# A change to a kernel

A Trainium2 kernel in raw Bass. Each change is traced through the code before it is run; then its result is given, and at the end why.

## The inputs

From the reference program:

~~~python
kernel_name = 'mk_xattn_ffn_d1_seqx_r8_6baa46'
~~~

The reference program's inputs, by name, type and shape:

~~~text
x: float32 [8, 256, 128]
ctx_1024: float32 [8, 256, 128]
L0_xattn_Wq: float32 [128, 128]
L0_xattn_bq: float32 [128]
L0_xattn_Wk: float32 [128, 128]
L0_xattn_bk: float32 [128]
L0_xattn_Wv: float32 [128, 128]
L0_xattn_bv: float32 [128]
L0_xattn_Wo: float32 [128, 128]
L0_xattn_bo: float32 [128]
L0_ffn_Wr: float32 [128, 8]
L0_ffn_br: float32 [8]
L0_ffn_W1: float32 [8, 128, 256]
L0_ffn_b1: float32 [8, 256]
L0_ffn_W2: float32 [8, 256, 128]
L0_ffn_b2: float32 [8, 128]
~~~

## The kernel

This version passes the check below. Parts that the changes do not touch are left out, as marked.

~~~python
import concourse.bass as bass
from concourse import mybir
from contextlib import ExitStack
F32 = mybir.dt.float32
F32R = mybir.dt.float32r
U32 = mybir.dt.uint32
ALU = mybir.AluOpType
ACT = mybir.ActivationFunctionType
AX = mybir.AxisListType
B, S, D = 8, 256, 128
H, DK = 16, 8
E, DF = 8, 256
P = 128
NT = S // P
TILES = E * DF // P
HG = 8
SHIFT_ROW = 4 * DK
EPS = 1e-5
EXP_SCALE = float(DK) ** -0.5
P_BUFS = 8
G_BUFS = 8
W2_LAG = 4
SLOTS = 16
LAG_A, LAG_M, LAG_B, LAG_C, LAG_D = 0, 1, 2, 3, 4
STEPS = B + LAG_D
MISC = {"heads": 1, "ctxT": 2, "wo": 3, "inT": 5, "x2T": 6, "router": 7, "qk": 8, "cwT": 10,
        "shift0": 11, "v": 12}
LN1_STATS, LN1_OUT, LN2_OUT, QK_LO = 2, 4, 5, 9
VALUES = {5: (0, 0), 7: (0, 1), 8: (1, 0), 9: (1, 1), 12: (2, 0), 13: (2, 1)}
MISC_LAG = {"shift1": LAG_M, "heads": LAG_C, "ctxT": LAG_C, "wo": LAG_C, "inT": LAG_A, "qk": LAG_A,
            "x2T": LAG_C, "router": LAG_C, "v": LAG_M, "shift0": LAG_M, "cwT": LAG_C}
BIAS2_SLOT = 8
SETUP_STEP = 1
LOADS_QK, LOADS_V, LOADS_W2, LOADS_TAIL = 4, 2, 3, 4
PARTS_DMAS = 8
ROUTE_CHAIN = 8
class Batch:
    def __init__(self, t, c):
        self.t, self.c = t, c
        self.n = 2 * t + c
        self.par = c % 2
    def back(self, lag):
        return Batch(self.t, self.c - lag)
    def live(self):
        return not isinstance(self.n, int) or 0 <= self.n < B
def stack_dmas(n):
    return PARTS_DMAS * n + (max(n - 2, 0) if isinstance(n, int) else n - 2)
def m_turn(n):
    return 3 if isinstance(n, int) and n + LAG_M < LAG_D else 1
def head_of(n):
    g, j, c = n // HG, n // 4 % 2, n % 4
    return g * HG + c * 2 + j
def wait_alone(eng, semaphore, value):
    if not isinstance(value, int):
        value = eng.to_reg(value)
        eng.wait_ge(semaphore, 1)
    eng.wait_ge(semaphore, value)
def steps(eng, one_step):
    first, last = LAG_D, B
    for c in range(first):
        one_step(Batch(0, c))
    with eng.Fori(first // 2, last // 2) as t:
        one_step(Batch(t, 0))
        one_step(Batch(t, 1))
    for c in range(last, STEPS):
        one_step(Batch(0, c))
def xattn_moe(nc, x, ctx_in, Wq, bq, Wk, bk, Wv, bv, Wo, bo, Wr, br, W1, b1, W2, b2, out):
    es = ExitStack()
    with es:
        def sb(name, shape, dt=F32):
            return es.enter_context(nc.sbuf_tensor(name, shape, dt))
        def ps(name, shape):
            return es.enter_context(nc.psum_tensor(name, shape, F32))
        def sem(name):
            return es.enter_context(nc.semaphore(name))
        x_all = sb("x_all", [P, B * NT, D])
        c_cur = sb("c_cur", [P, 2, NT, D])
        xn = sb("xn", [P, 2, NT, D])
        inT = sb("inT", [P, 2, 2, S])
        q_hi = sb("q_hi", [P, 2, S], F32R)
        q_lo = sb("q_lo", [P, 2, S], F32R)
        k_hi = sb("k_hi", [P, 2, S], F32R)
        k_lo = sb("k_lo", [P, 2, S], F32R)
        Qs = [sb(f"Qs{n}", [P, H, S], F32R) for n in range(2)]
        Ks = [sb(f"Ks{n}", [P, H, S], F32R) for n in range(2)]
        v_pad = sb("v_pad", [P, 2, NT, H, 32])
        negm = sb("negm", [P, 2, NT, H])
# ... lines 88 to 96 left out
        mv = sb("mv", [P, 2, NT, 2])
        rstd = sb("rstd", [P, 2, NT])
        var_eps = sb("var_eps", [P, 2, NT])
        x2n = sb("x2n", [P, NT, D])
# ... lines 101 to 117 left out
        g_t = sb("g_t", [P, G_BUFS, S])
# ... lines 119 to 128 left out
        wv = sb("wv", [P, D])
        wo = sb("wo", [P, D])
        wr = sb("wr", [P, E])
        bq_c = sb("bq_c", [P, 1])
        bk_c = sb("bk_c", [P, 1])
        bv_b = sb("bv_b", [P, 1, D])
        bo_b = sb("bo_b", [P, 1, D])
        br_b = sb("br_b", [P, 1, E])
        w1_hi = sb("w1_hi", [P, TILES, P], F32R)
        w1_lo = sb("w1_lo", [P, TILES, P], F32R)
        w2_hi = sb("w2_hi", [P, TILES, P], F32R)
        w2_lo = sb("w2_lo", [P, TILES, P], F32R)
        w1_in, w2_in = (cw_b[:, n, :, :].rearrange("p e s -> p (e s)").rearrange("p (n d) -> p n d", d=P)
                        for n in range(2))
        b1_in = sb("b1_in", [P, TILES])
        b1_neg = sb("b1_neg", [P, TILES])
        b1_cols = sb("b1_cols", [P, TILES, E])
        b2_in = sb("b2_in", [E, D])
        bias2 = sb("bias2", [E, D])
        s_bank = [ps(f"s_bank{n}", [P, NT, S]) for n in range(2)]
        m_bank = ps("m_bank", [P, NT, S])
        o_bank = ps("o_bank", [P, 2, S])
        z_bank = [ps(f"z_bank{n}", [P, 512]) for n in range(2)]
        y_bank = ps("y_bank", [P, 512])
        misc = ps("misc", [P, 512])
        cw_dram = nc.dram_tensor("cw_scratch", (2, E, S), F32, kind="Internal").ap()
# ... lines 155 to 158 left out
        wv_loaded = sem("wv_loaded")
        wtail_loaded = sem("wtail_loaded")
        w1_loaded = sem("w1_loaded")
        w2_loaded = sem("w2_loaded")
        const_ready = sem("const_ready")
        ident_step = sem("ident_step")
        w_hi_ready = sem("w_hi_ready")
        w_lo_ready = sem("w_lo_ready")
        q_rows_ready = sem("q_rows_ready")
        k_zero = sem("k_zero")
        k_rows_ready = sem("k_rows_ready")
# ... lines 170 to 172 left out
        b1_cols_ready = sem("b1_cols_ready")
        bias2_ready = sem("bias2_ready")
        setup_bias2 = sem("setup_bias2")
# ... lines 176 to 178 left out
        rstd_ready = [sem("ln1_rstd_ready"), sem("ln2_rstd_ready")]
        xn_ready = sem("xn_ready")
        xbo_ready = sem("xbo_ready")
        inT_ps = sem("inT_ps")
        inT_ready = sem("inT_ready")
        qk_ps = sem("qk_ps")
        qk_hi_ready = sem("qk_hi_ready")
        qk_lo_ready = sem("qk_lo_ready")
        v_ps = sem("v_ps")
        v_ready = sem("v_ready")
        stacked = [sem("stacked0"), sem("stacked1")]
        m_ready = sem("m_ready")
        negm_ready = sem("negm_ready")
# ... lines 192 to 207 left out
        x2n_ready = sem("x2n_ready")
# ... lines 209 to 222 left out
        g_ready = sem("g_ready")
# ... lines 224 to 231 left out
        def m_scores(b, h):
            if m_turn(b.n) == 1:
                return m_bank[:, :, :]
            n = (H * b.n + h) % m_turn(b.n)
            return m_bank[:, :, :] if n == 0 else z_bank[n - 1][:, :].rearrange("p (t s) -> p t s", t=NT)
        @block.sync
        def _(sp):
            sp.dma_start(x_all[:, 0:NT, :], x[:, 0:NT, :]).then_inc(x0_loaded, 16)
            sp.dma_start(c_cur[:, 0, :, :], ctx_in[:, 0:NT, :]).then_inc(c_loaded, 16)
            sp.dma_start(wq[:, :], Wq).then_inc(wqk_loaded, 16)
            sp.dma_start(wk[:, :], Wk).then_inc(wqk_loaded, 16)
            sp.dma_start(bq_c[:, :], bq).then_inc(wqk_loaded, 16)
            sp.dma_start(bk_c[:, :], bk).then_inc(wqk_loaded, 16)
            sp.dma_start(x_all[:, NT:, :], x[:, NT:, :]).then_inc(x_loaded, 16)
            def later_loads():
                sp.dma_start(wv[:, :], Wv).then_inc(wv_loaded, 16)
                sp.dma_start(bv_b[:, 0, :], bv.broadcast_to([P, D])).then_inc(wv_loaded, 16)
                sp.dma_start(bo_b[:, 0, :], bo.broadcast_to([P, D])).then_inc(wtail_loaded, 16)
                sp.dma_start(br_b[:, 0, :], br.broadcast_to([P, E])).then_inc(wtail_loaded, 16)
                sp.dma_start(wo[:, :], Wo).then_inc(wtail_loaded, 16)
                sp.dma_start(wr[:, :], Wr).then_inc(wtail_loaded, 16)
                sp.dma_start(w1_in, W1).then_inc(w1_loaded, 16)
                sp.dma_start(w2_in, W2).then_inc(w2_loaded, 16)
                sp.dma_start(b1_in[:, :], b1).then_inc(w2_loaded, 16)
                sp.dma_start(b2_in[:, :], b2).then_inc(w2_loaded, 16)
            def stack(b, g, bb):
                heads = slice(HG * g, HG * (g + 1))
                rows = slice(64 * g, 64 * g + 64)
                parts, scores = 2 * b.n + 2, H * bb.n + HG * (g + 1)
                if not isinstance(b.n, int):
                    parts, scores = sp.to_reg(parts), sp.to_reg(scores)
                sp.wait_ge(qk_lo_ready, parts)
                if bb.live():
                    sp.wait_ge(s_ready, scores)
                if isinstance(b.n, int) and b.n < 2:
                    sp.wait_ge(q_rows_ready, 2 * b.n + g + 1)
                    sp.wait_ge(k_rows_ready, 2 * b.n + g + 1)
                for r, (q, k) in enumerate(((q_hi, k_hi), (q_hi, k_lo), (q_lo, k_hi), (q_lo, k_lo))):
                    part = slice(DK * r, DK * (r + 1))
                    sp.dma_start(Qs[b.par][part, heads, :].bitcast(F32), q[rows, b.par, :].bitcast(F32))\
                      .then_inc(stacked[g], 16)
                    sp.dma_start(Ks[b.par][part, heads, :].bitcast(F32), k[rows, b.par, :].bitcast(F32))\
                      .then_inc(stacked[g], 16)
                if not isinstance(b.n, int) or b.n >= 2:
                    sp.dma_start(Qs[b.par][SHIFT_ROW:SHIFT_ROW + 2, heads, :].bitcast(F32), zero_rows[:, :])\
                      .then_inc(stacked[g], 16)
            def shift(b, g):
                heads = slice(HG * g, HG * (g + 1))
                sp.wait_ge(shift_ready[g], b.n + 1)
                sp.dma_start(Qs[b.par][SHIFT_ROW:SHIFT_ROW + 2, heads, :].bitcast(F32),
                             shift_rows[:, g, :].bitcast(F32)).then_inc(shifts_in[g], 16)
            def one_step(i):
                a, m, bb, cc, dd = (i.back(lag) for lag in (LAG_A, LAG_M, LAG_B, LAG_C, LAG_D))
                if a.live() and not (isinstance(a.n, int) and a.n == 0):
                    sp.dma_start(c_cur[:, a.par, :, :], ctx_in[:, bass.ds(NT * a.n, NT), :])\
                      .then_inc(c_loaded, 16)
                if a.live():
                    stack(a, 0, bb)
                if isinstance(i.n, int) and i.n == 0:
                    stack(a, 1, bb)
                    later_loads()
                if m.live():
                    shift(m, 0)
                if a.live() and not (isinstance(i.n, int) and i.n == 0):
                    stack(a, 1, bb)
                if m.live():
                    shift(m, 1)
                if dd.live():
                    wait_alone(sp, out_ready, dd.n + 2)
                    sp.dma_start(out[:, bass.ds(NT * dd.n, NT), :],
                                 x_all[:, bass.ds(NT * dd.n, NT), :]).then_inc(stored, 16)
# ... lines 303 to 305 left out
        def _(pool):
# ... lines 307 to 311 left out
            pool.memset(eps[:, :], EPS)
            for e in range(E):
                last = pool.memset(expert_no[:, e:e + 1], float(e))
            last.then_inc(const_ready, 1)
            def query_rows(n):
                for g in range(2):
                    pool.memset(Qs[n][:, HG * g:HG * (g + 1), :].bitcast(F32), 0.0).then_inc(q_rows_ready, 1)
            def inverse_root(b, ln):
                pool.wait_ge(aggr_ready[ln], NT * b.n + NT)
                pool.tensor_tensor(var_eps[:, ln, :], mv[:, ln, :, 1], eps[:, :], ALU.add)\
                    .then_inc(vareps_ready[ln], 1)
                pool.wait_ge(vareps_ready[ln], b.n + 1)
                pool.tensor_tensor(rstd[:, ln, :], var_eps[:, ln, :], half[:, :], ALU.pow)\
                    .then_inc(rstd_ready[ln], 1)
            def one_step(i):
                a, cc, dd = (i.back(lag) for lag in (LAG_A, LAG_C, LAG_D))
                if isinstance(i.n, int) and i.n == 0:
                    inverse_root(a, 0)
                    query_rows(0)
                if isinstance(i.n, int) and i.n == 0:
                    query_rows(1)
                    pool.memset(zero_rows[:, :], 0.0)
                    pool.memset(b1_cols[:, :, :], 0.0).then_inc(const_ready, 1)
                for s in range(SLOTS):
                    if dd.live():
                        pool.wait_ge(g_hi_ready, TILES * dd.n + s + 1)
                        pool.tensor_tensor(g_lo[:, s % G_BUFS, :], g_t[:, s % G_BUFS, :],
                                           g_hi[:, s % G_BUFS, :].bitcast(F32), ALU.subtract)\
                            .then_inc(g_lo_ready, 1)
                    if s == LN1_STATS and a.live() and not (isinstance(a.n, int) and a.n == 0):
                        inverse_root(a, 0)
                    if s == MISC["wo"] and cc.live():
                        inverse_root(cc, 1)
                    if s == LN1_OUT + 1 and a.live():
                        pool.wait_ge(wtail_loaded, 16 * LOADS_TAIL)
                        pool.wait_ge(xn_ready, NT * a.n + NT)
                        xb = x_all[:, bass.ds(NT * a.n, NT), :]
                        pool.tensor_tensor(xb, xb, bo_b[:, :, :].broadcast_to([P, NT, D]), ALU.add)\
                            .then_inc(xbo_ready, 1)
                    if s == MISC["x2T"] and cc.live():
                        pool.wait_ge(x2T_copy, 2 * cc.n + 2)
                        pool.tensor_tensor(x2T_lo[:, cc.par, :], x2T[:, :], x2T_hi[:, cc.par, :].bitcast(F32),
                                           ALU.subtract).then_inc(x2T_ready, 1)
                if isinstance(i.n, int) and i.n == SETUP_STEP:
                    pool.wait_ge(w2_loaded, 16 * LOADS_W2)
                    pool.wait_ge(const_ready, 2)
                    for e in range(E):
                        last = pool.tensor_copy(b1_cols[:, 2 * e:2 * e + 2, e], b1_in[:, 2 * e:2 * e + 2])
                    last.then_inc(b1_cols_ready, 1)
                    for k, (w_lo, w_in, w_hi) in enumerate(((w1_lo, w1_in, w1_hi), (w2_lo, w2_in, w2_hi))):
                        pool.wait_ge(w_hi_ready, k + 1)
                        if k == 1:
                            pool.wait_ge(setup_bias2, 1)
                        pool.tensor_tensor(w_lo[:, :, :], w_in, w_hi[:, :, :].bitcast(F32), ALU.subtract)\
                            .then_inc(w_lo_ready, 1)
            pool.wait_ge(const_ready, 1)
            steps(pool, one_step)
        @block.scalar
        def _(act):
            def take_shift(b, g):
                act.wait_ge(shift_ps[g], b.n + 1)
                act.activation(shift_rows[:, g, :], misc[0:2 * HG, 0:S], ACT.Copy).then_inc(shift_ready[g], 1)
            def one_step(i):
                a, m, bb, cc, dd = (i.back(lag) for lag in (LAG_A, LAG_M, LAG_B, LAG_C, LAG_D))
# ... lines 376 to 380 left out
                for s in range(SLOTS):
# ... lines 382 to 388 left out
                    if dd.live():
                        act.wait_ge(g_ready, TILES * dd.n + s + 1)
                        act.activation(g_hi[:, s % G_BUFS, :], g_t[:, s % G_BUFS, :], ACT.Copy)\
                           .then_inc(g_hi_ready, 1)
                    if s == MISC["ctxT"] and cc.live():
                        act.wait_ge(ctxT_ps, cc.n + 1)
                        act.activation(ctxT[:, :], misc[:, 0:S], ACT.Copy).then_inc(ctxT_ready, 1)
                    if s == MISC["inT"] and a.live():
                        act.wait_ge(inT_ps, a.n + 1)
                        act.activation(inT[:, a.par, :, :], misc[:, :].rearrange("p (w t) -> p w t", w=2),
                                       ACT.Copy).then_inc(inT_ready, 1)
                    if s == MISC["qk"] and a.live():
                        act.wait_ge(qk_ps, a.n + 1)
                        act.activation(q_hi[:, a.par, :], misc[:, 0:S], ACT.Identity, bias=bq_c[:, :])\
                           .then_inc(qk_hi_ready, 1)
                        act.activation(k_hi[:, a.par, :], misc[:, S:2 * S], ACT.Identity, bias=bk_c[:, :])\
                           .then_inc(qk_hi_ready, 1)
                    if s == MISC["x2T"] and cc.live():
                        act.wait_ge(x2T_ps, cc.n + 1)
                        act.activation(x2T[:, :], misc[:, 0:S], ACT.Copy).then_inc(x2T_copy, 1)
                        act.activation(x2T_hi[:, cc.par, :], misc[:, 0:S], ACT.Copy).then_inc(x2T_copy, 1)
                    if s == MISC["router"] + 1 and cc.live():
                        act.wait_ge(shifted_ready, cc.n + 1)
# ... lines 412 to 437 left out
        def _(dve):
            def key_rows(n):
                for g in range(2):
                    heads = slice(HG * g, HG * (g + 1))
                    dve.memset(Ks[n][:, heads, :].bitcast(F32), 0.0).then_inc(k_zero, 1)
                    dve.wait_ge(k_zero, 2 * n + g + 1)
                    dve.memset(Ks[n][SHIFT_ROW:SHIFT_ROW + 2, heads, :].bitcast(F32), 1.0)\
                       .then_inc(k_rows_ready, 1)
            dve.memset(empty_turn[:, :], 0.0).then_inc(out_ready, 1)
            def statistics(b, ln, src):
                for t in range(NT):
                    last = dve.bn_stats(stats[:, ln, t, :], src(t))
                last.then_inc(stat_ready[ln], 1)
                wait_alone(dve, stat_ready[ln], b.n + 1)
                for t in range(NT):
                    dve.bn_aggr(mv[:, ln, t, :], stats[:, ln, t, :]).then_inc(aggr_ready[ln], 1)
            def normalise(b, ln, src, dst, done):
                dve.wait_ge(rstd_ready[ln], b.n + 1)
                for t in range(NT):
                    dve.tensor_scalar(dst(t), src(t), mv[:, ln, t, 0:1], rstd[:, ln, t:t + 1],
                                      ALU.subtract, ALU.mult).then_inc(done, 1)
            def split_maxima(b, g):
                whole = negm[:, b.par, :, HG * g:HG * (g + 1)]
                wait_alone(dve, negm_ready, H * b.n + HG * (g + 1))
                dve.tensor_copy(negm_parts[:, g, :, 0, :], whole).then_inc(parts_hi[g], 1)
                dve.wait_ge(parts_hi[g], b.n + 1)
                dve.tensor_tensor(negm_parts[:, g, :, 1, :], whole, negm_parts[:, g, :, 0, :].bitcast(F32),
                                  ALU.subtract).then_inc(parts_ready[g], 1)
            def x_tile(b):
                return lambda t: x_all[:, bass.ds(NT * b.n + t, 1), :]
            def x_batch(b):
                return x_all[:, bass.ds(NT * b.n, NT), :]
            links = [0]
            def link(b, ins):
                links[0] += 1
                ins.then_inc(route_step, 1)
                dve.wait_ge(route_step, ROUTE_CHAIN * b.n + links[0])
            def rank(b):
                links[0] = 0
                dve.wait_ge(router_ps, b.n + 1)
                dve.tensor_tensor(logits[:, :, :], misc[:, 0:NT * E].rearrange("p (t e) -> p t e", t=NT),
                                  br_b[:, :, :].broadcast_to([P, NT, E]), ALU.add).then_inc(logits_ready, 1)
                wait_alone(dve, logits_ready, b.n + 1)
                dve.max(out=top[:, 0, :], in_=logits[:, 0, :])
                link(b, dve.max(out=top[:, 1, :], in_=logits[:, 1, :]))
                dve.tensor_tensor(shifted[:, :, :], logits[:, :, :], top[:, :, 0:1].broadcast_to([P, NT, E]),
                                  ALU.subtract).then_inc(shifted_ready, 1)
                dve.max_index(top_i[:, 0, :], top[:, 0, :], logits[:, 0, :])
                link(b, dve.max_index(top_i[:, 1, :], top[:, 1, :], logits[:, 1, :]))
                link(b, dve.tensor_copy(top_f[:, :, :], top_i[:, :, :]))
# ... lines 488 to 502 left out
            def one_step(i):
                a, m, bb, cc, dd = (i.back(lag) for lag in (LAG_A, LAG_M, LAG_B, LAG_C, LAG_D))
                static = isinstance(i.n, int)
                for s in range(SLOTS):
                    if dd.live():
                        dve.wait_ge(z_ready, TILES * dd.n + s + 1)
                        if s == 0:
                            dve.wait_ge(cw_b_ready, 16 * dd.n + 16)
                        dve.scalar_tensor_tensor(g_t[:, s % G_BUFS, :], z_bank[s % 2][:, 0:S], b1_neg[:, s:s + 1],
                                                 cw_b[:, dd.par, s // 2, :], op0=ALU.max, op1=ALU.mult)\
                           .then_inc(g_ready, 1)
                    if m.live():
                        dve.wait_ge(m_ready, H * m.n + s + 1)
                        dve.tensor_reduce(negm[:, m.par, :, s], m_scores(m, s), AX.X, ALU.max, negate=True)\
                           .then_inc(negm_ready, 1)
                        if s % HG == HG - 1:
                            split_maxima(m, s // HG)
# ... lines 520 to 525 left out
                    if s == MISC["heads"] and cc.live():
# ... lines 527 to 530 left out
                        dve.tensor_tensor(ctxn[:, :, :, :], heads[:, :, :, 0:DK],
                                          rden[:, :, :].rearrange("p t (h o) -> p t h o", o=1)
                                          .broadcast_to([P, NT, H, DK]), ALU.mult).then_inc(ctxn_ready, 1)
                    if s == LN1_OUT and a.live():
                        normalise(a, 0, x_tile(a), lambda t: xn[:, a.par, t, :], xn_ready)
                        if static and i.n == 0:
                            key_rows(0)
# ... lines 538 to 544 left out
                    if s == LN2_OUT and cc.live():
                        normalise(cc, 1, x_tile(cc), lambda t: x2n[:, t, :], x2n_ready)
                    if s == QK_LO and a.live():
                        dve.wait_ge(qk_hi_ready, 2 * a.n + 2)
                        for n, (w_c, hi, lo) in enumerate(((bq_c, q_hi, q_lo), (bk_c, k_hi, k_lo))):
                            dve.scalar_tensor_tensor(lo[:, a.par, :], misc[:, n * S:(n + 1) * S], w_c[:, :],
                                                     hi[:, a.par, :].bitcast(F32), op0=ALU.add,
                                                     op1=ALU.subtract).then_inc(qk_lo_ready, 1)
# ... lines 553 to 583 left out
                if static and i.n == SETUP_STEP:
                    dve.wait_ge(setup_bias2, 1)
                    dve.tensor_tensor(bias2[:, :], misc[0:E, 0:D], b2_in[:, :], ALU.add).then_inc(bias2_ready, 1)
            steps(dve, one_step)
        @block.tensor
        def _(pe):
            taken = {"shift1": lambda b: (shift_ready[1], b.n + 1), "heads": lambda b: (ctxn_ready, b.n + 1),
                     "ctxT": lambda b: (ctxT_ready, b.n + 1), "wo": lambda b: (x2_ready, b.n + 1),
                     "inT": lambda b: (inT_ready, b.n + 1), "qk": lambda b: (qk_lo_ready, 2 * b.n + 2),
# ... lines 593 to 596 left out
            def bank_taken():
                if last_use[0]:
                    name, b = last_use[0]
                    pe.wait_ge(*(taken[name](b) if name in taken else b))
            def transpose(dst, src):
                return pe.transpose(dst, src, ident[0:src.shape[0], 0:src.shape[0]])
# ... lines 603 to 668 left out
            def hidden(b, n, m):
                if n == 0:
                    pe.wait_ge(x2T_ready, b.n + 1)
                    pe.wait_ge(w_lo_ready, 2)
                    if m.live():
                        pe.wait_ge(negm_ready, H * m.n)
                if n >= 2:
                    pe.wait_ge(g_ready, TILES * b.n + n - 1)
                z = z_bank[n % 2][:, 0:S]
                for k, (w, xT) in enumerate(((w1_hi, x2T_hi), (w1_hi, x2T_lo), (w1_lo, x2T_hi))):
                    last = pe.matmul(z, w[:, n, :], xT[:, b.par, :], start=k == 0, stop=k == 2)
                last.then_inc(z_ready, 1)
            def down(b, n):
                pe.wait_ge(g_lo_ready, TILES * b.n + n + 1)
                if n == 0:
                    pe.wait_ge(out_ready, b.n + 1)
                for k, (w, g) in enumerate(((w2_lo, g_hi), (w2_hi, g_hi), (w2_hi, g_lo))):
                    last = pe.matmul(y_bank[:, 0:S], w[:, n, :], g[:, n % G_BUFS, :],
                                     start=n == 0 and k == 0, stop=n == TILES - 1 and k == 2)
                if n == TILES - 1:
                    last.then_inc(y_ready, 1)
# ... lines 690 to 705 left out
            def one_step(i):
# ... lines 707 to 709 left out
                for s in range(SLOTS):
# ... lines 711 to 720 left out
                    if dd.live():
# ... lines 722 to 724 left out
                        if s == BIAS2_SLOT:
                            pe.wait_ge(cwT_ready, dd.n + 1)
                            pe.wait_ge(bias2_ready, 1)
                            pe.matmul(y_bank[:, 0:S], bias2[:, :], cwT[:, dd.par, :], start=False, stop=False)
                    if m.live():
                        if s % HG == 0:
                            pe.wait_ge(stacked[s // HG], 16 * stack_dmas(m.n + 1))
                        ahead = m_turn(m.n) - 1
                        if not isinstance(m.n, int) or H * m.n + s > ahead:
                            pe.wait_ge(negm_ready, H * m.n + s - ahead)
                        scores = m_scores(m, s)
# ... lines 736 to 739 left out
                    for name, slot in MISC.items():
# ... lines 741 to 762 left out
                if isinstance(i.n, int) and i.n == SETUP_STEP:
                    bank_taken()
                    pe.wait_ge(b1_cols_ready, 1)
                    for n in range(TILES):
                        last = pe.matmul(misc[0:E, 0:D], b1_cols[:, n, :], w2_in[:, n, :], start=n == 0,
                                         stop=n == TILES - 1)
                    last.then_inc(setup_bias2, 1)
                    last_use[0] = ("setup", (bias2_ready, 1))
            pe.wait_ge(ident_step, 2)
            steps(pe, one_step)
_INS = ['x', 'ctx_1024', 'L0_xattn_Wq', 'L0_xattn_bq', 'L0_xattn_Wk', 'L0_xattn_bk', 'L0_xattn_Wv', 'L0_xattn_bv',
# ... lines 774 to 789 left out
def kernel(**inputs):
# ... lines 791 to 796 left out
    for name in _INS:
        a = _np.ascontiguousarray(_laid_out(name, _np.asarray(inputs[name])))
        arrays[f"in_{name}_dram"] = a
        args.append(nc.dram_tensor(f"in_{name}_dram", a.shape, _mybir.dt.from_np(a.dtype), kind="ExternalInput").ap())
    args.append(nc.dram_tensor("out_0_dram", (P, B * NT, D), F32, kind="ExternalOutput").ap())
# ... lines 802 to 806 left out
~~~

## The check

Each version is built for the chip and then run in the instruction-level simulator with its race detector on. The run must end, and the outputs must be finite and agree with the reference within bounds. A version can fail by a data race, a semaphore race, a deadlock, NaN or inf, wrong values, a read of memory that it has not written, or a refusal by the build. The simulator fills memory that was never written with NaN and refuses most reads of bytes that still belong to an earlier tile.

## Change 1, to the kernel above

~~~diff
--- before.py
+++ after.py
@@ -18,7 +18,7 @@
 EPS = 1e-5
 EXP_SCALE = float(DK) ** -0.5
 P_BUFS = 8
-G_BUFS = 8
+G_BUFS = 4
 W2_LAG = 4
 SLOTS = 16
 LAG_A, LAG_M, LAG_B, LAG_C, LAG_D = 0, 1, 2, 3, 4
@@ -30,7 +30,7 @@
 MISC_LAG = {"shift1": LAG_M, "heads": LAG_C, "ctxT": LAG_C, "wo": LAG_C, "inT": LAG_A, "qk": LAG_A,
             "x2T": LAG_C, "router": LAG_C, "v": LAG_M, "shift0": LAG_M, "cwT": LAG_C}
 BIAS2_SLOT = 8
-SETUP_STEP = 1
+SETUP_STEP, BIAS_FROM = 1, 12
 LOADS_QK, LOADS_V, LOADS_W2, LOADS_TAIL = 4, 2, 3, 4
 PARTS_DMAS = 8
 ROUTE_CHAIN = 8
@@ -45,8 +45,6 @@
         return not isinstance(self.n, int) or 0 <= self.n < B
 def stack_dmas(n):
     return PARTS_DMAS * n + (max(n - 2, 0) if isinstance(n, int) else n - 2)
-def m_turn(n):
-    return 3 if isinstance(n, int) and n + LAG_M < LAG_D else 1
 def head_of(n):
     g, j, c = n // HG, n // 4 % 2, n % 4
     return g * HG + c * 2 + j
@@ -77,6 +75,8 @@
         c_cur = sb("c_cur", [P, 2, NT, D])
         xn = sb("xn", [P, 2, NT, D])
         inT = sb("inT", [P, 2, 2, S])
+        q_whole = sb("q_whole", [P, S])
+        k_whole = sb("k_whole", [P, S])
         q_hi = sb("q_hi", [P, 2, S], F32R)
         q_lo = sb("q_lo", [P, 2, S], F32R)
         k_hi = sb("k_hi", [P, 2, S], F32R)
@@ -97,6 +97,9 @@
         mv = sb("mv", [P, 2, NT, 2])
         rstd = sb("rstd", [P, 2, NT])
         var_eps = sb("var_eps", [P, 2, NT])
+        neg_mean = sb("neg_mean", [P, 2, NT])
+        nmr = sb("nmr", [P, 2, NT])
+        minus_one = sb("minus_one", [P, NT])
         x2n = sb("x2n", [P, NT, D])
         x2T = sb("x2T", [P, S])
         x2T_hi = sb("x2T_hi", [P, 2, S], F32R)
@@ -146,9 +149,8 @@
         b2_in = sb("b2_in", [E, D])
         bias2 = sb("bias2", [E, D])
         s_bank = [ps(f"s_bank{n}", [P, NT, S]) for n in range(2)]
-        m_bank = ps("m_bank", [P, NT, S])
         o_bank = ps("o_bank", [P, 2, S])
-        z_bank = [ps(f"z_bank{n}", [P, 512]) for n in range(2)]
+        turn_banks = [ps(f"turn_bank{n}", [P, 512]) for n in range(3)]
         y_bank = ps("y_bank", [P, 512])
         misc = ps("misc", [P, 512])
         cw_dram = nc.dram_tensor("cw_scratch", (2, E, S), F32, kind="Internal").ap()
@@ -165,7 +167,6 @@
         w_hi_ready = sem("w_hi_ready")
         w_lo_ready = sem("w_lo_ready")
         q_rows_ready = sem("q_rows_ready")
-        k_zero = sem("k_zero")
         k_rows_ready = sem("k_rows_ready")
         v_zero = sem("v_zero")
         v_cols_ready = sem("v_cols_ready")
@@ -177,12 +178,14 @@
         aggr_ready = [sem("ln1_aggr_ready"), sem("ln2_aggr_ready")]
         vareps_ready = [sem("ln1_vareps_ready"), sem("ln2_vareps_ready")]
         rstd_ready = [sem("ln1_rstd_ready"), sem("ln2_rstd_ready")]
+        nmr_ready = [sem("ln1_nmr_ready"), sem("ln2_nmr_ready")]
         xn_ready = sem("xn_ready")
         xbo_ready = sem("xbo_ready")
         inT_ps = sem("inT_ps")
         inT_ready = sem("inT_ready")
         qk_ps = sem("qk_ps")
         qk_hi_ready = sem("qk_hi_ready")
+        qk_whole_ready = sem("qk_whole_ready")
         qk_lo_ready = sem("qk_lo_ready")
         v_ps = sem("v_ps")
         v_ready = sem("v_ready")
@@ -229,11 +232,12 @@
         out_ready = sem("out_ready")
         stored = sem("stored")
         block = es.enter_context(nc.Block())
-        def m_scores(b, h):
-            if m_turn(b.n) == 1:
-                return m_bank[:, :, :]
-            n = (H * b.n + h) % m_turn(b.n)
-            return m_bank[:, :, :] if n == 0 else z_bank[n - 1][:, :].rearrange("p (t s) -> p t s", t=NT)
+        def turn_bank(n):
+            return turn_banks[n % 3]
+        def hidden_bank(n, m):
+            return turn_bank(2 * n if m.live() else n)[:, 0:S]
+        def scores_bank(h, d):
+            return turn_bank(2 * h + 1 if d.live() else h)[:, :].rearrange("p (t s) -> p t s", t=NT)
         @block.sync
         def _(sp):
             sp.dma_start(x_all[:, 0:NT, :], x[:, 0:NT, :]).then_inc(x0_loaded, 16)
@@ -243,35 +247,34 @@
             sp.dma_start(bq_c[:, :], bq).then_inc(wqk_loaded, 16)
             sp.dma_start(bk_c[:, :], bk).then_inc(wqk_loaded, 16)
             sp.dma_start(x_all[:, NT:, :], x[:, NT:, :]).then_inc(x_loaded, 16)
-            def later_loads():
-                sp.dma_start(wv[:, :], Wv).then_inc(wv_loaded, 16)
-                sp.dma_start(bv_b[:, 0, :], bv.broadcast_to([P, D])).then_inc(wv_loaded, 16)
-                sp.dma_start(bo_b[:, 0, :], bo.broadcast_to([P, D])).then_inc(wtail_loaded, 16)
-                sp.dma_start(br_b[:, 0, :], br.broadcast_to([P, E])).then_inc(wtail_loaded, 16)
-                sp.dma_start(wo[:, :], Wo).then_inc(wtail_loaded, 16)
-                sp.dma_start(wr[:, :], Wr).then_inc(wtail_loaded, 16)
-                sp.dma_start(w1_in, W1).then_inc(w1_loaded, 16)
-                sp.dma_start(w2_in, W2).then_inc(w2_loaded, 16)
-                sp.dma_start(b1_in[:, :], b1).then_inc(w2_loaded, 16)
-                sp.dma_start(b2_in[:, :], b2).then_inc(w2_loaded, 16)
+            sp.dma_start(wv[:, :], Wv).then_inc(wv_loaded, 16)
+            sp.dma_start(bv_b[:, 0, :], bv.broadcast_to([P, D])).then_inc(wv_loaded, 16)
+            sp.dma_start(bo_b[:, 0, :], bo.broadcast_to([P, D])).then_inc(wtail_loaded, 16)
+            sp.dma_start(br_b[:, 0, :], br.broadcast_to([P, E])).then_inc(wtail_loaded, 16)
+            sp.dma_start(wo[:, :], Wo).then_inc(wtail_loaded, 16)
+            sp.dma_start(wr[:, :], Wr).then_inc(wtail_loaded, 16)
+            sp.dma_start(w1_in, W1).then_inc(w1_loaded, 16)
+            sp.dma_start(w2_in, W2).then_inc(w2_loaded, 16)
+            sp.dma_start(b1_in[:, :], b1).then_inc(w2_loaded, 16)
+            sp.dma_start(b2_in[:, :], b2).then_inc(w2_loaded, 16)
             def stack(b, g, bb):
                 heads = slice(HG * g, HG * (g + 1))
                 rows = slice(64 * g, 64 * g + 64)
-                parts, scores = 2 * b.n + 2, H * bb.n + HG * (g + 1)
+                his, los, scores = 2 * b.n + 2, 2 * b.n + 2, H * bb.n + HG * (g + 1)
                 if not isinstance(b.n, int):
-                    parts, scores = sp.to_reg(parts), sp.to_reg(scores)
-                sp.wait_ge(qk_lo_ready, parts)
+                    his, los, scores = sp.to_reg(his), sp.to_reg(los), sp.to_reg(scores)
                 if bb.live():
                     sp.wait_ge(s_ready, scores)
                 if isinstance(b.n, int) and b.n < 2:
                     sp.wait_ge(q_rows_ready, 2 * b.n + g + 1)
                     sp.wait_ge(k_rows_ready, 2 * b.n + g + 1)
-                for r, (q, k) in enumerate(((q_hi, k_hi), (q_hi, k_lo), (q_lo, k_hi), (q_lo, k_lo))):
-                    part = slice(DK * r, DK * (r + 1))
-                    sp.dma_start(Qs[b.par][part, heads, :].bitcast(F32), q[rows, b.par, :].bitcast(F32))\
-                      .then_inc(stacked[g], 16)
-                    sp.dma_start(Ks[b.par][part, heads, :].bitcast(F32), k[rows, b.par, :].bitcast(F32))\
-                      .then_inc(stacked[g], 16)
+                sp.wait_ge(qk_hi_ready, his)
+                for r, dst, src in ((0, Qs, q_hi), (0, Ks, k_hi), (1, Qs, q_hi), (2, Ks, k_hi),
+                                    (2, Qs, q_lo), (1, Ks, k_lo), (3, Qs, q_lo), (3, Ks, k_lo)):
+                    if r == 2 and src is q_lo:
+                        sp.wait_ge(qk_lo_ready, los)
+                    sp.dma_start(dst[b.par][DK * r:DK * (r + 1), heads, :].bitcast(F32),
+                                 src[rows, b.par, :].bitcast(F32)).then_inc(stacked[g], 16)
                 if not isinstance(b.n, int) or b.n >= 2:
                     sp.dma_start(Qs[b.par][SHIFT_ROW:SHIFT_ROW + 2, heads, :].bitcast(F32), zero_rows[:, :])\
                       .then_inc(stacked[g], 16)
@@ -289,7 +292,6 @@
                     stack(a, 0, bb)
                 if isinstance(i.n, int) and i.n == 0:
                     stack(a, 1, bb)
-                    later_loads()
                 if m.live():
                     shift(m, 0)
                 if a.live() and not (isinstance(i.n, int) and i.n == 0):
@@ -309,6 +311,7 @@
             pool.affine_select(out=ident[:, :], in_=ident[:, :], compare_op=ALU.not_equal, fill=1.0,
                                base=0, pattern=[[-1, P]], channel_multiplier=1).then_inc(ident_step, 1)
             pool.memset(half[:, :], -0.5)
+            pool.memset(minus_one[:, :], -1.0)
             pool.memset(eps[:, :], EPS)
             for e in range(E):
                 last = pool.memset(expert_no[:, e:e + 1], float(e))
@@ -318,11 +321,28 @@
                     pool.memset(Qs[n][:, HG * g:HG * (g + 1), :].bitcast(F32), 0.0).then_inc(q_rows_ready, 1)
             def inverse_root(b, ln):
                 pool.wait_ge(aggr_ready[ln], NT * b.n + NT)
+                pool.tensor_tensor(neg_mean[:, ln, :], mv[:, ln, :, 0], minus_one[:, :], ALU.mult)
                 pool.tensor_tensor(var_eps[:, ln, :], mv[:, ln, :, 1], eps[:, :], ALU.add)\
                     .then_inc(vareps_ready[ln], 1)
                 pool.wait_ge(vareps_ready[ln], b.n + 1)
                 pool.tensor_tensor(rstd[:, ln, :], var_eps[:, ln, :], half[:, :], ALU.pow)\
                     .then_inc(rstd_ready[ln], 1)
+                pool.wait_ge(rstd_ready[ln], b.n + 1)
+                pool.tensor_tensor(nmr[:, ln, :], neg_mean[:, ln, :], rstd[:, ln, :], ALU.mult)\
+                    .then_inc(nmr_ready[ln], 1)
+            def prepare_experts(k):
+                if k == 0:
+                    pool.wait_ge(w2_loaded, 16 * LOADS_W2)
+                    pool.wait_ge(const_ready, 2)
+                    for e in range(E):
+                        last = pool.tensor_copy(b1_cols[:, 2 * e:2 * e + 2, e], b1_in[:, 2 * e:2 * e + 2])
+                    last.then_inc(b1_cols_ready, 1)
+                else:
+                    pool.wait_ge(setup_bias2, 1)
+                w_lo, w_in, w_hi = ((w1_lo, w1_in, w1_hi), (w2_lo, w2_in, w2_hi))[k]
+                pool.wait_ge(w_hi_ready, k + 1)
+                pool.tensor_tensor(w_lo[:, :, :], w_in, w_hi[:, :, :].bitcast(F32), ALU.subtract)\
+                    .then_inc(w_lo_ready, 1)
             def one_step(i):
                 a, cc, dd = (i.back(lag) for lag in (LAG_A, LAG_C, LAG_D))
                 if isinstance(i.n, int) and i.n == 0:
@@ -342,32 +362,32 @@
                         inverse_root(a, 0)
                     if s == MISC["wo"] and cc.live():
                         inverse_root(cc, 1)
-                    if s == LN1_OUT + 1 and a.live():
+                    if s == QK_LO and a.live():
+                        pool.wait_ge(qk_whole_ready, 2 * a.n + 2)
+                        for whole, hi, lo in ((q_whole, q_hi, q_lo), (k_whole, k_hi, k_lo)):
+                            pool.tensor_tensor(lo[:, a.par, :], whole[:, :], hi[:, a.par, :].bitcast(F32),
+                                               ALU.subtract).then_inc(qk_lo_ready, 1)
+                    if s == QK_LO and a.live():
                         pool.wait_ge(wtail_loaded, 16 * LOADS_TAIL)
                         pool.wait_ge(xn_ready, NT * a.n + NT)
                         xb = x_all[:, bass.ds(NT * a.n, NT), :]
                         pool.tensor_tensor(xb, xb, bo_b[:, :, :].broadcast_to([P, NT, D]), ALU.add)\
                             .then_inc(xbo_ready, 1)
+                    if s == QK_LO and isinstance(i.n, int) and i.n in (SETUP_STEP, SETUP_STEP + 1):
+                        prepare_experts(i.n - SETUP_STEP)
                     if s == MISC["x2T"] and cc.live():
                         pool.wait_ge(x2T_copy, 2 * cc.n + 2)
                         pool.tensor_tensor(x2T_lo[:, cc.par, :], x2T[:, :], x2T_hi[:, cc.par, :].bitcast(F32),
                                            ALU.subtract).then_inc(x2T_ready, 1)
-                if isinstance(i.n, int) and i.n == SETUP_STEP:
-                    pool.wait_ge(w2_loaded, 16 * LOADS_W2)
-                    pool.wait_ge(const_ready, 2)
-                    for e in range(E):
-                        last = pool.tensor_copy(b1_cols[:, 2 * e:2 * e + 2, e], b1_in[:, 2 * e:2 * e + 2])
-                    last.then_inc(b1_cols_ready, 1)
-                    for k, (w_lo, w_in, w_hi) in enumerate(((w1_lo, w1_in, w1_hi), (w2_lo, w2_in, w2_hi))):
-                        pool.wait_ge(w_hi_ready, k + 1)
-                        if k == 1:
-                            pool.wait_ge(setup_bias2, 1)
-                        pool.tensor_tensor(w_lo[:, :, :], w_in, w_hi[:, :, :].bitcast(F32), ALU.subtract)\
-                            .then_inc(w_lo_ready, 1)
             pool.wait_ge(const_ready, 1)
             steps(pool, one_step)
         @block.scalar
         def _(act):
+            def normalise(b, ln, dst, done):
+                act.wait_ge(nmr_ready[ln], b.n + 1)
+                for t in range(NT):
+                    act.activation(dst[:, t, :], x_all[:, bass.ds(NT * b.n + t, 1), :], ACT.Identity,
+                                   bias=nmr[:, ln, t:t + 1], scale=rstd[:, ln, t:t + 1]).then_inc(done, 1)
             def take_shift(b, g):
                 act.wait_ge(shift_ps[g], b.n + 1)
                 act.activation(shift_rows[:, g, :], misc[0:2 * HG, 0:S], ACT.Copy).then_inc(shift_ready[g], 1)
@@ -390,6 +410,10 @@
                         act.wait_ge(g_ready, TILES * dd.n + s + 1)
                         act.activation(g_hi[:, s % G_BUFS, :], g_t[:, s % G_BUFS, :], ACT.Copy)\
                            .then_inc(g_hi_ready, 1)
+                    if s == LN1_OUT and a.live():
+                        normalise(a, 0, xn[:, a.par, :, :], xn_ready)
+                    if s == LN2_OUT and cc.live():
+                        normalise(cc, 1, x2n, x2n_ready)
                     if s == MISC["ctxT"] and cc.live():
                         act.wait_ge(ctxT_ps, cc.n + 1)
                         act.activation(ctxT[:, :], misc[:, 0:S], ACT.Copy).then_inc(ctxT_ready, 1)
@@ -403,6 +427,10 @@
                            .then_inc(qk_hi_ready, 1)
                         act.activation(k_hi[:, a.par, :], misc[:, S:2 * S], ACT.Identity, bias=bk_c[:, :])\
                            .then_inc(qk_hi_ready, 1)
+                        act.activation(q_whole[:, :], misc[:, 0:S], ACT.Identity, bias=bq_c[:, :])\
+                           .then_inc(qk_whole_ready, 1)
+                        act.activation(k_whole[:, :], misc[:, S:2 * S], ACT.Identity, bias=bk_c[:, :])\
+                           .then_inc(qk_whole_ready, 1)
                     if s == MISC["x2T"] and cc.live():
                         act.wait_ge(x2T_ps, cc.n + 1)
                         act.activation(x2T[:, :], misc[:, 0:S], ACT.Copy).then_inc(x2T_copy, 1)
@@ -439,10 +467,7 @@
             def key_rows(n):
                 for g in range(2):
                     heads = slice(HG * g, HG * (g + 1))
-                    dve.memset(Ks[n][:, heads, :].bitcast(F32), 0.0).then_inc(k_zero, 1)
-                    dve.wait_ge(k_zero, 2 * n + g + 1)
-                    dve.memset(Ks[n][SHIFT_ROW:SHIFT_ROW + 2, heads, :].bitcast(F32), 1.0)\
-                       .then_inc(k_rows_ready, 1)
+                    dve.memset(Ks[n][:, heads, :].bitcast(F32), 1.0).then_inc(k_rows_ready, 1)
             dve.memset(empty_turn[:, :], 0.0).then_inc(out_ready, 1)
             def statistics(b, ln, src):
                 for t in range(NT):
@@ -451,11 +476,6 @@
                 wait_alone(dve, stat_ready[ln], b.n + 1)
                 for t in range(NT):
                     dve.bn_aggr(mv[:, ln, t, :], stats[:, ln, t, :]).then_inc(aggr_ready[ln], 1)
-            def normalise(b, ln, src, dst, done):
-                dve.wait_ge(rstd_ready[ln], b.n + 1)
-                for t in range(NT):
-                    dve.tensor_scalar(dst(t), src(t), mv[:, ln, t, 0:1], rstd[:, ln, t:t + 1],
-                                      ALU.subtract, ALU.mult).then_inc(done, 1)
             def split_maxima(b, g):
                 whole = negm[:, b.par, :, HG * g:HG * (g + 1)]
                 wait_alone(dve, negm_ready, H * b.n + HG * (g + 1))
@@ -508,12 +528,12 @@
                         dve.wait_ge(z_ready, TILES * dd.n + s + 1)
                         if s == 0:
                             dve.wait_ge(cw_b_ready, 16 * dd.n + 16)
-                        dve.scalar_tensor_tensor(g_t[:, s % G_BUFS, :], z_bank[s % 2][:, 0:S], b1_neg[:, s:s + 1],
+                        dve.scalar_tensor_tensor(g_t[:, s % G_BUFS, :], hidden_bank(s, m), b1_neg[:, s:s + 1],
                                                  cw_b[:, dd.par, s // 2, :], op0=ALU.max, op1=ALU.mult)\
                            .then_inc(g_ready, 1)
                     if m.live():
                         dve.wait_ge(m_ready, H * m.n + s + 1)
-                        dve.tensor_reduce(negm[:, m.par, :, s], m_scores(m, s), AX.X, ALU.max, negate=True)\
+                        dve.tensor_reduce(negm[:, m.par, :, s], scores_bank(s, dd), AX.X, ALU.max, negate=True)\
                            .then_inc(negm_ready, 1)
                         if s % HG == HG - 1:
                             split_maxima(m, s // HG)
@@ -531,10 +551,8 @@
                         dve.tensor_tensor(ctxn[:, :, :, :], heads[:, :, :, 0:DK],
                                           rden[:, :, :].rearrange("p t (h o) -> p t h o", o=1)
                                           .broadcast_to([P, NT, H, DK]), ALU.mult).then_inc(ctxn_ready, 1)
-                    if s == LN1_OUT and a.live():
-                        normalise(a, 0, x_tile(a), lambda t: xn[:, a.par, t, :], xn_ready)
-                        if static and i.n == 0:
-                            key_rows(0)
+                    if s == LN1_OUT and static and i.n == 0:
+                        key_rows(0)
                     if s == MISC["wo"] and cc.live():
                         dve.wait_ge(wo_ps, cc.n + 1)
                         dve.wait_ge(xbo_ready, cc.n + 1)
@@ -542,14 +560,6 @@
                                           x_batch(cc), ALU.add).then_inc(x2_ready, 1)
                         wait_alone(dve, x2_ready, cc.n + 1)
                         statistics(cc, 1, x_tile(cc))
-                    if s == LN2_OUT and cc.live():
-                        normalise(cc, 1, x_tile(cc), lambda t: x2n[:, t, :], x2n_ready)
-                    if s == QK_LO and a.live():
-                        dve.wait_ge(qk_hi_ready, 2 * a.n + 2)
-                        for n, (w_c, hi, lo) in enumerate(((bq_c, q_hi, q_lo), (bk_c, k_hi, k_lo))):
-                            dve.scalar_tensor_tensor(lo[:, a.par, :], misc[:, n * S:(n + 1) * S], w_c[:, :],
-                                                     hi[:, a.par, :].bitcast(F32), op0=ALU.add,
-                                                     op1=ALU.subtract).then_inc(qk_lo_ready, 1)
                     if s == MISC["router"] and cc.live():
                         rank(cc)
                     if s == MISC["router"] + 1 and cc.live():
@@ -583,13 +593,13 @@
                     dve.tensor_scalar(b1_neg[:, :], b1_in[:, :], -1.0, None, ALU.mult).then_inc(b1_neg_ready, 1)
                 if static and i.n == SETUP_STEP:
                     dve.wait_ge(setup_bias2, 1)
-                    dve.tensor_tensor(bias2[:, :], misc[0:E, 0:D], b2_in[:, :], ALU.add).then_inc(bias2_ready, 1)
+                    dve.tensor_tensor(bias2[:, :], y_bank[0:E, 0:D], b2_in[:, :], ALU.add).then_inc(bias2_ready, 1)
             steps(dve, one_step)
         @block.tensor
         def _(pe):
             taken = {"shift1": lambda b: (shift_ready[1], b.n + 1), "heads": lambda b: (ctxn_ready, b.n + 1),
                      "ctxT": lambda b: (ctxT_ready, b.n + 1), "wo": lambda b: (x2_ready, b.n + 1),
-                     "inT": lambda b: (inT_ready, b.n + 1), "qk": lambda b: (qk_lo_ready, 2 * b.n + 2),
+                     "inT": lambda b: (inT_ready, b.n + 1), "qk": lambda b: (qk_whole_ready, 2 * b.n + 2),
                      "x2T": lambda b: (x2T_copy, 2 * b.n + 2), "router": lambda b: (logits_ready, b.n + 1),
                      "v": lambda b: (v_ready, b.n + 1), "shift0": lambda b: (shift_ready[0], b.n + 1),
                      "cwT": lambda b: (cwT_ready, b.n + 1)}
@@ -672,9 +682,11 @@
                     pe.wait_ge(w_lo_ready, 2)
                     if m.live():
                         pe.wait_ge(negm_ready, H * m.n)
-                if n >= 2:
-                    pe.wait_ge(g_ready, TILES * b.n + n - 1)
-                z = z_bank[n % 2][:, 0:S]
+                elif m.live() and n >= 2:
+                    pe.wait_ge(negm_ready, H * m.n + n - 1)
+                elif n >= 3:
+                    pe.wait_ge(g_ready, TILES * b.n + n - 2)
+                z = hidden_bank(n, m)
                 for k, (w, xT) in enumerate(((w1_hi, x2T_hi), (w1_hi, x2T_lo), (w1_lo, x2T_hi))):
                     last = pe.matmul(z, w[:, n, :], xT[:, b.par, :], start=k == 0, stop=k == 2)
                 last.then_inc(z_ready, 1)
@@ -682,6 +694,7 @@
                 pe.wait_ge(g_lo_ready, TILES * b.n + n + 1)
                 if n == 0:
                     pe.wait_ge(out_ready, b.n + 1)
+                    pe.wait_ge(bias2_ready, 1)
                 for k, (w, g) in enumerate(((w2_lo, g_hi), (w2_hi, g_hi), (w2_hi, g_lo))):
                     last = pe.matmul(y_bank[:, 0:S], w[:, n, :], g[:, n % G_BUFS, :],
                                      start=n == 0 and k == 0, stop=n == TILES - 1 and k == 2)
@@ -724,19 +737,29 @@
                         hidden(dd, s, m)
                         if s == BIAS2_SLOT:
                             pe.wait_ge(cwT_ready, dd.n + 1)
-                            pe.wait_ge(bias2_ready, 1)
                             pe.matmul(y_bank[:, 0:S], bias2[:, :], cwT[:, dd.par, :], start=False, stop=False)
                     if m.live():
                         if s % HG == 0:
                             pe.wait_ge(stacked[s // HG], 16 * stack_dmas(m.n + 1))
-                        ahead = m_turn(m.n) - 1
-                        if not isinstance(m.n, int) or H * m.n + s > ahead:
-                            pe.wait_ge(negm_ready, H * m.n + s - ahead)
-                        scores = m_scores(m, s)
+                        if dd.live():
+                            if s >= 1:
+                                pe.wait_ge(g_ready, TILES * dd.n + s)
+                        elif H * m.n + s >= 3:
+                            pe.wait_ge(negm_ready, H * m.n + max(s - 2, 0))
+                        scores = scores_bank(s, dd)
                         for t in range(NT):
                             last = pe.matmul(scores[:, t, :], Qs[m.par][:, s, t * P:(t + 1) * P],
                                              Ks[m.par][:, s, :], start=True, stop=True)
                         last.then_inc(m_ready, 1)
+                    if isinstance(i.n, int) and i.n == SETUP_STEP and s >= BIAS_FROM:
+                        if s == BIAS_FROM:
+                            pe.wait_ge(b1_cols_ready, 1)
+                        per_slot = TILES // (SLOTS - BIAS_FROM)
+                        for n in range((s - BIAS_FROM) * per_slot, (s - BIAS_FROM + 1) * per_slot):
+                            last = pe.matmul(y_bank[0:E, 0:D], b1_cols[:, n, :], w2_in[:, n, :], start=n == 0,
+                                             stop=n == TILES - 1)
+                        if n == TILES - 1:
+                            last.then_inc(setup_bias2, 1)
                     for name, slot in MISC.items():
                         b = i.back(MISC_LAG[name])
                         if slot == s and b.live():
@@ -760,14 +783,6 @@
                     for t in range(NT):
                         last = transpose(y_bank[:, t * P:(t + 1) * P], yT[:, t * P:(t + 1) * P])
                     last.then_inc(out_ps, 1)
-                if isinstance(i.n, int) and i.n == SETUP_STEP:
-                    bank_taken()
-                    pe.wait_ge(b1_cols_ready, 1)
-                    for n in range(TILES):
-                        last = pe.matmul(misc[0:E, 0:D], b1_cols[:, n, :], w2_in[:, n, :], start=n == 0,
-                                         stop=n == TILES - 1)
-                    last.then_inc(setup_bias2, 1)
-                    last_use[0] = ("setup", (bias2_ready, 1))
             pe.wait_ge(ident_step, 2)
             steps(pe, one_step)
 _INS = ['x', 'ctx_1024', 'L0_xattn_Wq', 'L0_xattn_bq', 'L0_xattn_Wk', 'L0_xattn_bk', 'L0_xattn_Wv', 'L0_xattn_bv',
~~~

### Trace

1. Hunks in order.
- `G_BUFS` goes 8→4 (g_t, g_hi, g_lo slots). `BIAS_FROM = 12` is new and `m_turn` goes.
- SBUF gains `q_whole`, `k_whole`, `neg_mean`, `nmr`, `minus_one`.
- PSUM: `m_bank` and two `z_bank` become three `turn_banks`. `k_zero` goes; `nmr_ready` and `qk_whole_ready` come.
- SP: later loads are issued up front. `stack` waits on `qk_hi_ready`, then on `qk_lo_ready`.
- Pool: computes `nmr`, takes over q_lo/k_lo, moves the `bo` add to slot 9, and splits expert preparation over steps 1 and 2.
- ScalarE: takes over both normalisations and writes the whole q/k.
- DVE: loses normalise and lo, sets all of Ks to 1.0, and reads `y_bank` for bias2.
- PE: new bank waits; setup matmuls go to `y_bank` in slots 12–15 of step 1.

2. Space and operands. PSUM is 2 s_bank + o + 3 turn + y + misc = 8 banks of 2 KiB. SBUF shrinks by about 12 KiB and gains a little over 2. The new Pool operands are all in SBUF. ScalarE reads misc or x_all with [P,1] bias and scale, which is legal.

3. Turn banks with m and dd both live (steps 4–8). PE issues hidden(s) in turn 2s and scores(s) in turn 2s+1.
- hidden(5) is turn 10, bank 1. The last user is turn 7, scores(3), needing negm 16m+4. The line gives `H * m.n + n - 1` = +4.
- scores(5) is turn 11, bank 2. The last user is turn 8, hidden(4), needing g_ready 16dd+5. `TILES * dd.n + s` gives it.
- hidden(0) in bank 0 waits negm 16m. The previous hidden(15), also bank 0, was consumed before `down(15)` could see its `g_lo_ready`.
- scores(0) in bank 1 follows the old turn 31 and hidden(1) in bank 2 follows turn 29; negm 16m covers both.

4. Single-stream steps. In steps 1–3 scores(s) uses bank s%3. For s=7 the last user is 4, and `max(s - 2, 0)` = 5 is exact. For s=0, bank 0 last held head 15, covered by 16m. At step 4, hidden(0) waits negm 48, so every earlier score is reduced. In steps 9–11 hidden(n) waits `n - 2`, the consumption of n−3.

5. Step 8→9: m is dead, so hidden(0) has no negm wait. Bank 1 last held scores(15) of m=7, and hidden(1) writes it with no wait of its own. g_ready 16 does not cover reduce(15), since DVE does the g_t work first in slot 15. Does anything else cover it? The second shift group needs `split_maxima(m, 1)`, which follows reduce(15) on DVE. `MISC_LAG["shift1"]` is `LAG_M` and SP's `shift(m, 1)` belongs to the same step, so PE's shift1 work fits the end of step 8, ahead of step 9's hidden tiles. The exact PE line is left out. Bank 2, scores(14), is covered: g_t(15) follows reduce(14) on DVE and `down(15)` depends on it. This stays a small residue.

6. Four g slots with `W2_LAG` 4. `hidden(dd, s, m)` is the last of its left-out group, with room for `down(dd, s - 4)` before it. With that order, down(s−4) waits g_lo_ready for s−4, so Pool has read g_t and g_hi of that slot. z_ready for s comes after that down's matmuls, since MATMULs complete in program order. DVE's g_t, ScalarE's g_hi and Pool's g_lo writes all follow z_ready s+1. At s=4, slot 0 is free by this chain; at s=0 of the next step, down(12..15) came first. The order rests on left-out lines 722–723.

7. DVE no longer waits for rstd. Can `bn_aggr` overwrite mv while Pool reads it? For LN1 of batch b+1, DVE in slot 0 of that step waits `m_ready` of batch b. That needs stacked, qk, inT, xn and nmr of b, so Pool has read both mean and variance. For LN2, `rank(cc)` waits router_ps, which depends on x2n and nmr. nmr and rstd rewrites follow the same chains, after ScalarE has used them.

8. Pool's `neg_mean` has no increment. The later var_eps and rstd instructions increment and are waited on before nmr; every Q7 core serves its own partitions in order and those completions join all eight. `minus_one` is set before the const_ready increment that Pool waits on. The result is x·rstd − mean·rstd, the same normalisation.

9. q/k whole. The misc bank is read four times on ScalarE; `taken["qk"]` waits for 2b+2 of the last two, which covers the hi reads in FIFO order. Can ScalarE rewrite q_whole while Pool reads the old one? PE's qk(a) comes after the slot-0 wait for `stacked[0]` of a−1, whose lo DMAs waited qk_lo_ready. Closed. The same stacked waits free q_lo and q_hi of a−2, including group 1's DMAs of that older batch.

10. `stack` pairs rows 0: hi/hi, 1: hi/k_lo, 2: q_lo/k_hi, 3: lo/lo, as before, eight DMAs. The lo wait precedes the first q_lo and also k_lo. The `s_ready` wait still precedes every overwrite of Qs and Ks.

11. Ks rows 34–127 are now 1.0, not 0. Qs is zero there through `query_rows`, so the products are 0. Rows 0–31 are overwritten by DMAs after k_rows_ready, and rows 32–33 should be 1.0. Count per group is unchanged.

12. Setup. PE slots 12..15 cover n 0–3 … 12–15 and raise setup_bias2 at 15. b1_cols_ready comes in Pool slot 9 before its w_hi wait, so PE is not stuck behind it. DVE reads y_bank after setup_bias2, and `down` n=0 waits bias2_ready before writing. w2_lo in step 2 still precedes nmr of cc=0 in Pool's queue, on which routing and so the cw_b overwrite depend. w1_lo is earlier still.

13. Cycles? Step slot 4 of ScalarE needs Pool slot 2; slot 5 needs Pool slot 3, then DVE slot 3, then PE slot 3. Pool slot 9 needs ScalarE slot 8 and PE slot 8, whose down(4) needs Pool slot 4 only. Nothing points forward. The `bo` add waits xn_ready, so ScalarE has read x; its consumer is three steps later.

14. Weighing. No printed line gives a certain fault. The riskiest new access is hidden(1) of step 9 writing bank 1 after scores(15) of step 8; what closes it is the shift1 work depending on `split_maxima`, through `wait_alone(dve, negm_ready, H * b.n + HG * (g + 1))`. The four-slot g ring closes through `pe.wait_ge(g_lo_ready, TILES * b.n + n + 1)`. The forecast is a pass, with a data race as the remaining risk.

Verdict before the run: it passes the check (chance of passing: 82 in 100).

### Result

The version passed the check.

## Why change 1 passed

A near version deadlocked:

~~~text
DeadlockException: Deadlock detected!
simulate(): machine quiescent with 53 timeline(s) still parked — deadlock:
  core 0 I-1686: parked on SemWait { wait: SyncWait { sync_type: semaphore, id: 142, ant_name: Some("m_ready"), wait_mode: sem_ge_imm, wait_value: Some(1), wait_reg: None }, receive_overhead_ns: 7 }
  core 0 I-2714: parked on SemWait { wait: SyncWait { sync_type: semaphore, id: 140, ant_name: Some("stacked0"), wait_mode: sem_ge_imm, wait_value: Some(128), wait_reg: None }, receive_overhead_ns: 29 }
[cut]
~~~

From that version to this one (the hunks that bear on the fault; 2 others are left out):

~~~diff
--- before.py
+++ after.py
@@ -248,15 +248,14 @@
             sp.dma_start(bk_c[:, :], bk).then_inc(wqk_loaded, 16)
             sp.dma_start(x_all[:, NT:, :], x[:, NT:, :]).then_inc(x_loaded, 16)
-            def later_loads():
-                sp.dma_start(wv[:, :], Wv).then_inc(wv_loaded, 16)
-                sp.dma_start(bv_b[:, 0, :], bv.broadcast_to([P, D])).then_inc(wv_loaded, 16)
-                sp.dma_start(bo_b[:, 0, :], bo.broadcast_to([P, D])).then_inc(wtail_loaded, 16)
-                sp.dma_start(br_b[:, 0, :], br.broadcast_to([P, E])).then_inc(wtail_loaded, 16)
-                sp.dma_start(wo[:, :], Wo).then_inc(wtail_loaded, 16)
-                sp.dma_start(wr[:, :], Wr).then_inc(wtail_loaded, 16)
-                sp.dma_start(w1_in, W1).then_inc(w1_loaded, 16)
-                sp.dma_start(w2_in, W2).then_inc(w2_loaded, 16)
-                sp.dma_start(b1_in[:, :], b1).then_inc(w2_loaded, 16)
-                sp.dma_start(b2_in[:, :], b2).then_inc(w2_loaded, 16)
+            sp.dma_start(wv[:, :], Wv).then_inc(wv_loaded, 16)
+            sp.dma_start(bv_b[:, 0, :], bv.broadcast_to([P, D])).then_inc(wv_loaded, 16)
+            sp.dma_start(bo_b[:, 0, :], bo.broadcast_to([P, D])).then_inc(wtail_loaded, 16)
+            sp.dma_start(br_b[:, 0, :], br.broadcast_to([P, E])).then_inc(wtail_loaded, 16)
+            sp.dma_start(wo[:, :], Wo).then_inc(wtail_loaded, 16)
+            sp.dma_start(wr[:, :], Wr).then_inc(wtail_loaded, 16)
+            sp.dma_start(w1_in, W1).then_inc(w1_loaded, 16)
+            sp.dma_start(w2_in, W2).then_inc(w2_loaded, 16)
+            sp.dma_start(b1_in[:, :], b1).then_inc(w2_loaded, 16)
+            sp.dma_start(b2_in[:, :], b2).then_inc(w2_loaded, 16)
             def stack(b, g, bb):
                 heads = slice(HG * g, HG * (g + 1))
@@ -294,5 +293,4 @@
                 if isinstance(i.n, int) and i.n == 0:
                     stack(a, 1, bb)
-                    later_loads()
                 if m.live():
                     shift(m, 0)
@@ -365,5 +363,10 @@
                     if s == MISC["wo"] and cc.live():
                         inverse_root(cc, 1)
-                    if s == LN1_OUT + 1 and a.live():
+                    if s == QK_LO and a.live():
+                        pool.wait_ge(qk_whole_ready, 2 * a.n + 2)
+                        for whole, hi, lo in ((q_whole, q_hi, q_lo), (k_whole, k_hi, k_lo)):
+                            pool.tensor_tensor(lo[:, a.par, :], whole[:, :], hi[:, a.par, :].bitcast(F32),
+                                               ALU.subtract).then_inc(qk_lo_ready, 1)
+                    if s == QK_LO and a.live():
                         pool.wait_ge(wtail_loaded, 16 * LOADS_TAIL)
                         pool.wait_ge(xn_ready, NT * a.n + NT)
@@ -373,9 +376,4 @@
                     if s == QK_LO and isinstance(i.n, int) and i.n in (SETUP_STEP, SETUP_STEP + 1):
                         prepare_experts(i.n - SETUP_STEP)
-                    if s == QK_LO and a.live():
-                        pool.wait_ge(qk_whole_ready, 2 * a.n + 2)
-                        for whole, hi, lo in ((q_whole, q_hi, q_lo), (k_whole, k_hi, k_lo)):
-                            pool.tensor_tensor(lo[:, a.par, :], whole[:, :], hi[:, a.par, :].bitcast(F32),
-                                               ALU.subtract).then_inc(qk_lo_ready, 1)
                     if s == MISC["x2T"] and cc.live():
                         pool.wait_ge(x2T_copy, 2 * cc.n + 2)
~~~

The start of the pipeline is where this could most easily have broken. In step 0, `stack` on SP waits `qk_lo_ready` before the q_lo and k_lo copies, and those parts now come from Pool.

In the near version Pool met the `bo` add first, at slot 5 (`LN1_OUT + 1`), with `pool.wait_ge(wtail_loaded, 16 * LOADS_TAIL)`, that is 64. SP issued those four loads only in `later_loads()`, after both step-0 stacks. SP waited for Pool's slot 9, and Pool waited for loads behind SP's wait. `stacked0` therefore never reached 128 = 16 × 8, and no score matmul raised `m_ready` to 1. These are the two printed waits. The printed lines do not name the SP and Pool waits, so that pair is read from the code.

This version cuts the cycle twice. The loads stand before any stack, and Pool does the lo subtraction before the `wtail_loaded` wait. Either cut alone against this cycle is not run.

Putting lo ahead of `prepare_experts` adds an edge: in step 1 `b1_cols` follows qk (PE slot 8). `BIAS_FROM = 12` puts PE's `b1_cols_ready` wait after qk; a start at slot 8, ahead of qk in PE's order, would likely close another cycle (not run).

The rule is from the code: an in-order queue must not wait on work queued behind its own wait.

The trace in hindsight. The forecast was right. Step 13 decided it with "Nothing points forward", but it followed only Pool, ScalarE, DVE and PE slots. It never traced SP's step-0 order against Pool's `wtail_loaded` wait, the real risk. Step 1 listed the moved loads, and step 10 placed the lo wait without asking what Pool meets first. Step 12 checked `b1_cols_ready` against the w_hi wait, not against qk at slot 8. 

Steps 5 and 6 rested on left-out PE lines: the place of the shift1 work, and down before hidden. The pass reports no race there in the simulator, which settles neither for the chip.

To carry over. When a producer moves to another engine's queue, list every wait that queue meets before it, and check that none needs a DMA or matmul queued behind the consumer's own wait, starting with step 0.
